# A change to a kernel

A Trainium2 kernel in raw Bass. Each change is traced through the code before it is run; then its result is given, and at the end why.

## The inputs

From the reference program:

~~~python
kernel_name = 'mk_hybrid_d1_jaxref_r8_ef65d2'
~~~

The reference program's inputs, by name, type and shape:

~~~text
L0_attn_a_x: float32 [4, 512, 128]
L0_attn_a_w_qkv: float32 [128, 384]
L0_attn_a_b_qkv: float32 [384]
L0_attn_a_w_proj: float32 [128, 128]
L0_attn_a_b_proj: float32 [128]
L0_attn_b_Wq: float32 [128, 128]
L0_attn_b_bq: float32 [128]
L0_attn_b_Wd: float32 [128, 32]
L0_attn_b_bd: float32 [32]
L0_attn_b_Wu: float32 [32, 256]
L0_attn_b_bu: float32 [256]
L0_attn_b_Wo: float32 [128, 128]
L0_attn_b_bo: float32 [128]
L0_ffn_wqkv: float32 [2, 128, 1536]
L0_ffn_q_scale: float32 [2, 64]
L0_ffn_k_scale: float32 [2, 64]
L0_ffn_wo: float32 [2, 512, 128]
L0_ffn_ln_g: float32 [2, 128]
L0_ffn_ln_b: float32 [2, 128]
L0_ffn_w1: float32 [2, 128, 682]
L0_ffn_b1: float32 [2, 682]
L0_ffn_w2: float32 [2, 341, 128]
L0_ffn_b2: float32 [2, 128]
~~~

## The kernel

This version passes the check below. Parts that the changes do not touch are left out, as marked.

~~~python
from contextlib import ExitStack
import numpy as np
import concourse.bass as bass
from concourse import mybir
F32 = mybir.dt.float32
F32R = mybir.dt.float32r
BF16 = mybir.dt.bfloat16
ACT = mybir.ActivationFunctionType
ALU = mybir.AluOpType
AX_X = mybir.AxisListType.X
P = 128
T = 512
NB = 2
BANKS = 8
HA, DA = 16, 8
# ... lines 16 to 21 left out
HW, DW, WIN = 8, 64, 64
PAIRS = HW // 2
TILES = T // P
LAYERS = 2
QK_SCALE = 8.0
HID = 341
# ... lines 28 to 43 left out
def constants():
# ... lines 45 to 52 left out
    half = np.arange(0, DW, 2, dtype=np.float32)
# ... lines 54 to 57 left out
    scale = base[None, :] ** ((t - T // 2) / np.float32(WIN // 2))[:, None]
    freqs, scale = (np.concatenate([a, a], -1) for a in (freqs, scale))
    cos, sin = np.cos(freqs), np.sin(freqs)
    sin = sin * np.where(np.arange(DW) < DW // 2, -1, 1)[None, :]
# ... lines 62 to 92 left out
def build(nc, a, out):
    x_d = a["L0_attn_a_x"]
    B = x_d.shape[0]
    with ExitStack() as top:
        def sb(name, shape, dt=F32, ctx=top):
            return ctx.enter_context(nc.sbuf_tensor(name, shape, dt))
        psum = top.enter_context(nc.psum_tensor("psum", [P, BANKS, T], F32))
        const = sb("const", [P, CONST_COLS])
        constb = sb("constb", [P, CONSTB_COLS], BF16)
        X = sb("X", [P, NB, T])
        Y = sb("Y", [P, NB, T])
        HH = sb("HH", [P, NB, T], F32R)
        HL = sb("HL", [P, NB, T], F32R)
        eps = sb("eps", [P, 1])
# ... lines 107 to 117 left out
        wo = sb("wo", [P, LAYERS, PAIRS, P])
        w1 = sb("w1", [P, LAYERS, 2 * HID])
        w2 = sb("w2", [P, LAYERS, 3, P])
        b1 = sb("b1", [P, LAYERS, 6])
        vecs = sb("vecs", [P, LAYERS, 3])
# ... lines 123 to 129 stand in the diff
        def cstb(name, lo=0, n=None):
            s, e = CONSTB[name]
            return constb[:, s + lo:e if n is None else s + lo + n]
        ident = cst("ident")
        def feed_forward_weights():
            pieces = []
# ... lines 136 to 143 stand in the diff
                    *((b1[0:w, layer, 3 * part + i:3 * part + i + 1],
                       row("L0_ffn_b1")[:, HID * part + lo:HID * part + lo + w].rearrange("a (p c) -> (a p) c", c=1))
                      for part in range(2) for i, (lo, w) in enumerate(HID_BLOCKS)),
                    (vecs[:, layer, 0:1], row("L0_ffn_ln_g").rearrange("a (p c) -> (a p) c", c=1)),
                    (vecs[:, layer, 1:2], row("L0_ffn_ln_b").rearrange("a (p c) -> (a p) c", c=1)),
                    (vecs[:, layer, 2:3], row("L0_ffn_b2").rearrange("a (p c) -> (a p) c", c=1)),
                ]
                for i, name in enumerate(("L0_ffn_q_scale", "L0_ffn_k_scale")):
# ... lines 152 to 154 left out
                    for half in range(2):
                        dst, src = at + 32 * half, 32 * (1 - half)
                        pieces.append((qks[:, 1, layer, dst:dst + 32], v[:, src:src + 32].to_broadcast([P, 32])))
            return pieces
        def wqkv_of(layer):
# ... lines 160 to 181 left out
        with block:
# ... lines 183 to 193 left out
            def _(sp):
                n = 0
                sp.dma_start(constb_f[:, :], a["constb"]).then_inc(s("tables"), 16)
                sp.wait_ge(s("minus"), 1)
                sp.dma_start(minus_ones[0], minus[:, :]).then_inc(s("loaded"), 16)
# ... lines 199 to 204 left out
                ):
                    sp.dma_start(dst, src).then_inc(s("loaded"), 16)
                    n += 16
                sp.wait_ge(s("loaded"), n)
# ... lines 209 to 215 stand in the diff
        g = Kept()
        g.psum, g.X, g.Y, g.eps, g.cst = psum, X, Y, eps, cst
        g.cstb, g.ident, g.x_d, g.wa, g.wpa = cstb, ident, x_d, wa, wpa
# ... lines 219 to 225 stand in the diff
            with ExitStack() as late:
                attention_a(nc, a, g, pair, late)
                feed_forward(nc, g, 0)
                attention_b(nc, g)
                feed_forward(nc, g, 1)
                store(nc, g, out, pair)
SHIFTED = [(slice(0, 64), slice(0, T), slice(0, T)), (slice(64, P), slice(1, T), slice(0, T - 1))]
def shift_high(nc, s, g, n, tag=""):
    for rows, to, of in SHIFTED:
        last = nc.vector.tensor_copy(g.HH[rows, n, to], g.Y[rows, n, of])
    last.then_inc(s(tag + "shift_high"), 1)
def shift_low(engine, wait_ge, s, g, n, tag="", one_at_a_time=False):
    wait_ge(s(tag + "shift_high"), 1)
    for i, (rows, to, of) in enumerate(SHIFTED):
        engine.tensor_tensor(g.HL[rows, n, to], g.Y[rows, n, of], g.HH[rows, n, to].bitcast(F32),
                             ALU.subtract).then_inc(s(tag + "shifted"), 1)
        if one_at_a_time:
            wait_ge(s(tag + "shifted"), i + 1)
def attention_a(nc, a, g, pair, late):
    psum, X, Y, ident = g.psum, g.X, g.Y, g.ident
    wa, wpa, bqk, bpa, x_d, parts_d = g.wa, g.wpa, g.bqk, g.bpa, g.x_d, g.parts_d
    OC = g.OC = late.enter_context(nc.sbuf_tensor("OC", [P, NB, 4, T], F32))
    with ExitStack() as ctx:
        def sb(name, shape, dt=F32):
            return ctx.enter_context(nc.sbuf_tensor(name, shape, dt))
# ... lines 251 to 254 left out
        def stack_up(sp, n, sem):
            for w, stack in ((0, QS), (1, KS)):
                slot = 0
                for first, last in RUNS:
# ... lines 259 to 261 left out
                    sp.dma_start(stack[DA * slot:DA * (slot + count), n, :, :], src).then_inc(sem, 16)
                    slot += count
            sp.dma_start(KS[GUARD_ROW:GUARD_ROW + 1, n, :, :], g.minus_ones).then_inc(sem, 16)
        with ExitStack() as prep:
# ... lines 266 to 276 left out
            with block:
# ... lines 278 to 287 left out
                def _(pool):
                    for i, stack in enumerate((QS, KS)):
                        rows = stack[64:P, :, :, :].rearrange("p n h t -> p (n h t)").bitcast(F32)
# ... lines 291 to 316 left out
                def _(act):
# ... lines 318 to 322 left out
                    for n in range(NB):
                        for w in range(2):
                            act.wait_ge(s("qk"), 2 * n + w + 1)
                            nc.scalar.activation(QF[:, n, w, :], psum[:, 4 * n + w, :], ACT.Identity,
                                                 bias=bqk[:, w:w + 1]).then_inc(s("qk_biased"), 1)
# ... lines 328 to 351 left out
                            nc.vector.tensor_copy(PRT[:, n, w, 1, :], R1[:, n, w, :]).then_inc(s("mid"), 1)
# ... lines 353 to 356 left out
        with ExitStack() as main:
            def sm(name, shape, dt=F32):
                return main.enter_context(nc.sbuf_tensor(name, shape, dt))
            PT = sm("PT", [P, 8, 4, T])
# ... lines 361 to 375 left out
            def bank(*use):
                return (0, 1, 7)[at[use] % 3]
# ... lines 378 to 383 left out
                    def take(*use):
                        if at[use] >= 3:
                            kind, i = ring[at[use] - 3]
                            pe.wait_ge(s("maxed" if kind == "tile" else "row_made"), i + 1)
                        return bank(*use)
# ... lines 389 to 506 left out
    g.wqkv_h = late.enter_context(nc.sbuf_tensor("wqkv_h", [P, LAYERS, 3 * T], F32R))
    g.wqkv_l = late.enter_context(nc.sbuf_tensor("wqkv_l", [P, LAYERS, 3 * T], F32R))
    with ExitStack() as tail:
# ... lines 510 to 512 left out
        RD = st("RD", [P, NB, 4, HA])
        OT = st("OT", [P, NB, 4, HA, DA])
        ON = st("ON", [P, NB, T])
# ... lines 516 to 595 left out
def variance_pe(nc, out, squared, mean):
    for t in range(4):
        last = nc.tensor.matmul(out[:, t:t + 1], squared[:, P * t:P * t + P], mean, start=True, stop=True)
    return last
def diagonals(nc, g, out, recip):
    return nc.vector.tensor_tensor(out, g.ident[:, None, :].to_broadcast([P, 4, P]),
                                   recip[:, :, None].to_broadcast([P, 4, P]), ALU.mult)
def norm_pe(nc, pe, s, g, b, tag=""):
    psum, X = g.psum, g.X
    for n in range(NB):
        pe.wait_ge(s(tag + "x_new"), n + 1)
        nc.tensor.matmul(psum[:, 4 * n, :], g.cst("center"), X[:, n, :], start=True, stop=True)\
          .then_inc(s(tag + "ln_centered"), 1)
    for n in range(NB):
        pe.wait_ge(s(tag + "ln_squared"), n + 1)
        variance_pe(nc, psum[:, 4 * n + 3, :], b["squared"][:, n, :], g.cst("mean")).then_inc(s(tag + "ln_var"), 1)
    for n in range(NB):
        pe.wait_ge(s(tag + "ln_diag"), n + 1)
        nc.tensor.matmul(psum[:, 4 * n + 1, :], g.cst("ones"), b["diag"][:, n, :, :].rearrange("p t c -> p (t c)"),
                         start=True, stop=True).then_inc(s(tag + "ln_spread"), 1)
def norm_act(nc, act, s, g, b, tag=""):
    psum, eps = g.psum, g.eps
    nc.scalar.preload_act_table_set(SQRT)
    for n in range(NB):
        act.wait_ge(s(tag + "ln_centered"), n + 1)
        nc.scalar.activation(b["squared"][:, n, :], psum[:, 4 * n, :], ACT.Square).then_inc(s(tag + "ln_squared"), 1)
# ... lines 622 to 625 left out
def norm_dve(nc, dve, s, g, b, dst, tag=""):
    psum = g.psum
    for n in range(NB):
        dve.wait_ge(s(tag + "ln_squared"), n + 1)
        nc.vector.tensor_copy(b["centered"][:, n, :], psum[:, 4 * n, :]).then_inc(s(tag + "ln_kept"), 1)
    for n in range(NB):
        dve.wait_ge(s(tag + "ln_sd"), n + 1)
        nc.vector.reciprocal(b["recip"][:, n, :], b["recip"][:, n, :]).then_inc(s(tag + "ln_recip"), 1)
        dve.wait_ge(s(tag + "ln_recip"), n + 1)
        diagonals(nc, g, b["diag"][:, n, :, :], b["recip"][:, n, :]).then_inc(s(tag + "ln_diag"), 1)
    for n in range(NB):
        dve.wait_ge(s(tag + "ln_kept"), n + 1)
        dve.wait_ge(s(tag + "ln_spread"), n + 1)
        nc.vector.tensor_tensor(dst[:, n, :], b["centered"][:, n, :], psum[:, 4 * n + 1, :], ALU.mult)\
          .then_inc(s(tag + "y_new"), 1)
def feed_forward_plan():
    tiles = LAYERS * NB * TILES
    plan = []
    def tile(k, *stages):
        if 0 <= k < tiles:
            plan.extend((stage, k) for stage in stages)
    def group(k, *stages):
        if k % TILES == TILES - 1 and 0 <= k < tiles:
# ... lines 649 to 667 stand in the diff
    HH, HL, wqkv_h, wqkv_l = g.HH, g.HL, g.wqkv_h, g.wqkv_l
    wo, w1, w2, b1, vecs = g.wo, g.w1, g.w2, g.b1, g.vecs
    GROUPS = LAYERS * NB
    TOTAL = GROUPS * TILES
    plan = feed_forward_plan()
    def place(k):
        return k // (NB * TILES), k // TILES % NB, k % TILES
    order = []
    for stage, i in plan:
        if stage == "project":
# ... lines 678 to 688 stand in the diff
        return at[kind, i] % BANKS
    FREED = {"q": ("sin_done", lambda i: 2 * i + 1), "k": ("sin_done", lambda i: 2 * i + 2),
# ... lines 691 to 699 stand in the diff
    with ExitStack() as ctx:
        def sb(name, shape, dt=F32):
# ... lines 702 to 724 stand in the diff
        s = Phase(nc, f"f{call}")
        block = nc.Block()
        with block:
            @block.sync
# ... lines 729 to 752 stand in the diff
                        k = i
# ... lines 754 to 784 stand in the diff
                    x = at[kind, i]
                    if x >= BANKS:
                        earlier, j = order[x - BANKS]
                        name, value = FREED[earlier]
                        pe.wait_ge(s(name), value(j))
                    return psum[:, x % BANKS, :]
                def project(k):
                    layer, n, t = place(k)
                    cols = slice(P * t, P * t + P)
                    if t == 0 and layer:
                        pe.wait_ge(s("shifted"), 2 * ((layer - 1) * NB + n) + 2)
# ... lines 796 to 799 left out
                    for w, kind in enumerate("qkv"):
                        dst = take(kind, k)
                        of = slice(T * w, T * w + T)
# ... lines 803 to 806 left out
                def turn(k):
                    pe.wait_ge(s("scaled"), k + 1)
                    for w, kind in enumerate(("turned_q", "turned_k")):
                        dst = take(kind, k)
# ... lines 811 to 814 left out
                def scores(k):
                    n, t = k // TILES, k % TILES
                    dst = [take("scores", 2 * k + w) for w in range(2)]
                    for w in range(2):
                        mask = cstb("mask_first" if t == 0 and w == 0 else "mask")
                        nc.tensor.matmul(dst[w].rearrange("p (c x) -> p c x", c=PAIRS), cstb("ident"),
                                         mask[:, None, :].to_broadcast([P, PAIRS, P]),
                                         start=True, stop=False, skip_group_check=True)
                    pe.wait_ge(s("qk_copied"), 2 * k + 2)
                    for turn_ in range(2):
                        for c in range(PAIRS):
                            for j in range(2):
                                w = (j + turn_) % 2
                                rows = slice(DW * j, DW * j + DW)
                                q = WIN * w
                                last = nc.tensor.matmul(
                                    dst[w][rows, P * c:P * c + P], QT[rows, k % 3, c, q:q + WIN],
                                    KT[rows, n % 2, c, P * t + q:P * t + q + P],
                                    start=False, stop=(c == PAIRS - 1), skip_group_check=True)
# ... lines 834 to 858 stand in the diff
                    elif stage == "turn":
                        turn(i)
                    elif stage == "scores":
                        scores(i)
                    elif stage == "turn_p":
# ... lines 864 to 869 stand in the diff
                        dst = take("wo", i)
                        for c in range(PAIRS):
                            last = nc.tensor.matmul(dst, wo[:, layer, c, :], OT[:, i % 2, c, :], start=(c == 0),
# ... lines 873 to 889 stand in the diff
                        for blk, (lo, w) in enumerate(HID_BLOCKS):
                            for kind, first in (("gate", HID), ("up", 0)):
                                nc.tensor.matmul(take(kind, 3 * i + blk)[0:w, :],
                                                 w1[:, layer, first + lo:first + lo + w],
                                                 mid[:, :], start=True, stop=True).then_inc(s(kind), 1)
                    elif stage == "w2":
                        layer = i // NB
                        dst = take("w2", i)
# ... lines 898 to 901 left out
                        last.then_inc(s("w2"), 1)
            @block.scalar
            def _(act):
                nc.scalar.preload_act_table_set(EXP_AND_LN)
                for stage, i in plan:
                    if stage == "project":
                        k = i
                        for w, kind in enumerate("qk"):
                            act.wait_ge(s("projected"), 3 * k + w + 1)
                            if k >= 2:
                                act.wait_ge(s("summed_squares"), k - 1)
# ... lines 913 to 922 stand in the diff
                        act.wait_ge(s("turned"), 2 * k + 1)
                        if k >= 3:
                            act.wait_ge(s("scores"), k - 2)
                        nc.scalar.activation(QT[:, k % 3, :, :],
                                             psum[:, bank("turned_q", k), :].rearrange("p (c x) -> p c x", c=PAIRS),
                                             ACT.Copy).then_inc(s("qk_copied"), 1)
                        act.wait_ge(s("turned"), 2 * k + 2)
                        nc.scalar.activation(KT[:, n % 2, :, WIN + P * t:WIN + P * t + P],
                                             psum[:, bank("turned_k", k), :].rearrange("p (c x) -> p c x", c=PAIRS),
                                             ACT.Copy).then_inc(s("qk_copied"), 1)
                    elif stage == "soften":
                        for u in (2 * i, 2 * i + 1):
                            act.wait_ge(s("maxed"), u + 1)
                            if u >= 4:
                                act.wait_ge(s("turned_p"), u - 3)
# ... lines 938 to 962 stand in the diff
                        act.wait_ge(s("raw"), 16)
                        nc.scalar.activation(wqkv_h[:, 1, cols], raw[:, cols], ACT.Copy).then_inc(s("weights_high"), 1)
                    elif stage == "center":
# ... lines 966 to 971 stand in the diff
                        for blk, (lo, w) in enumerate(HID_BLOCKS):
                            act.wait_ge(s("gate"), 3 * i + blk + 1)
                            nc.scalar.activation(gates[0:w, blk, :], psum[0:w, bank("gate", 3 * i + blk), :],
                                                 ACT.Gelu, bias=b1[0:w, layer, 3 + blk:4 + blk])\
                              .then_inc(s("gated"), 1)
                        nc.scalar.preload_act_table_set(EXP_AND_LN)
            @block.vector
            def _(dve):
                shift_high(nc, s, g, 1, "start_")
                for stage, i in plan:
                    if stage == "rope":
# ... lines 983 to 986 left out
                        for w, kind in enumerate("qk"):
                            dve.wait_ge(s("squared"), 2 * k + w + 1)
                            x = psum[:, bank(kind, k), :]
                            nc.vector.tensor_tensor(
                                A[:, k % 2, w, :].rearrange("p (h d) -> p h d", d=DW),
                                x.rearrange("p (h d) -> p h d", d=DW),
                                g.cos[:, layer, t, w, None, :].to_broadcast([P, HW, DW]), ALU.mult)
                            nc.vector.tensor_tensor(
                                BS[:, k % 2, w, :].rearrange("p (h s d) -> p h s d", s=2, d=DW // 2),
                                x.rearrange("p (h s d) -> p h s d", s=2, d=DW // 2)[:, :, ::-1, :],
# ... lines 997 to 1008 stand in the diff
                        for u in (2 * i, 2 * i + 1):
                            if u >= 4:
                                dve.wait_ge(s("exped"), u - 3)
# ... lines 1012 to 1049 stand in the diff
                          .then_inc(s("ln_done"), 1)
                    elif stage == "w1":
                        layer = i // NB
                        for blk, (lo, w) in enumerate(HID_BLOCKS):
                            dve.wait_ge(s("up"), 3 * i + blk + 1)
                            dve.wait_ge(s("gated"), 3 * i + blk + 1)
                            if i:
                                dve.wait_ge(s("w2"), i)
                            nc.vector.scalar_tensor_tensor(
                                out=hidden[0:w, blk, :], in0=psum[0:w, bank("up", 3 * i + blk), :],
                                scalar=b1[0:w, layer, blk:blk + 1], in1=gates[0:w, blk, :],
# ... lines 1061 to 1079 stand in the diff
    with ExitStack() as ctx:
        def sb(name, shape, dt=F32):
            return ctx.enter_context(nc.sbuf_tensor("b_" + name, shape, dt))
        first = ln_buffers(lambda name, *rest: sb("1" + name, *rest))
# ... lines 1084 to 1093 left out
        DEN = sb("DEN", [P, NB, 4, HA])
        OT = sb("OT", [P, NB, 4, HA, DA])
        ON = sb("ON", [P, NB, T])
# ... lines 1097 to 1100 left out
        with block:
            @block.gpsimd
            def _(pool):
                for n in range(NB):
                    nc.gpsimd.memset(LAT[32:33, n, :], 1.0).then_inc(s("ones"), 1)
                    pool.wait_ge(s("ones"), 2 * n + 1)
                    nc.gpsimd.memset(VT[:, n, :, P:P + HA], 1.0).then_inc(s("ones"), 1)
                    pool.wait_ge(s("ones"), 2 * n + 2)
            @block.tensor
            def _(pe):
                norm_pe(nc, pe, s, g, first)
                for n in range(NB):
                    pe.wait_ge(s("y_new"), n + 1)
# ... lines 1114 to 1151 left out
            def _(act):
                norm_act(nc, act, s, g, first)
                nc.scalar.preload_act_table_set(EXP_AND_LN)
                for n in range(NB):
                    act.wait_ge(s("latent"), n + 1)
                    nc.scalar.activation(LAT[0:32, n, :], psum[0:32, 4 * n + 1, :], ACT.Identity,
                                         bias=g.bd_b[:, 0:1]).then_inc(s("latent_ready"), 1)
# ... lines 1159 to 1231 left out
    psum, X, Y = g.psum, g.X, g.Y
# ... lines 1233 to 1277 left out
~~~

## The check

Each version is built for the chip and then run in the instruction-level simulator with its race detector on. The run must end, and the outputs must be finite and agree with the reference within bounds. A version can fail by a data race, a semaphore race, a deadlock, NaN or inf, wrong values, a read of memory that it has not written, or a refusal by the build. The simulator fills memory that was never written with NaN and refuses most reads of bytes that still belong to an earlier tile.

## Change 1, to the kernel above

~~~diff
--- before.py
+++ after.py
@@ -123,7 +123,7 @@
         qks = sb("qks", [P, 2, LAYERS, 2 * DW])
         cos = sb("cos", [P, LAYERS, TILES, 2, DW])
         sin = sb("sin", [P, LAYERS, TILES, 2, DW])
-        minus_half = sb("minus_half", [P, 2 * HW])
+        tiny = sb("tiny", [P, 2 * HW])
         def cst(name, lo=0, n=None):
             s, e = CONST[name]
             return const[:, s + lo:e if n is None else s + lo + n]
@@ -136,8 +136,10 @@
             for layer in range(LAYERS):
                 def row(name):
                     return a[name][layer:layer + 1]
+                by_head = row("L0_ffn_wo").rearrange("a (cc c j d) n -> c d (a cc) j n", cc=2, c=2, j=2)
                 pieces += [
-                    (wo[:, layer, :, :], row("L0_ffn_wo").rearrange("a (c p) n -> p (a c) n", p=P)),
+                    *((wo[DW * c:DW * c + DW, layer, 2 * cc:2 * cc + 2, :], by_head[c, :, cc])
+                      for c in range(2) for cc in range(2)),
                     (w1[:, layer, :], row("L0_ffn_w1").rearrange("a p n -> (a p) n")),
                     (w2[:, layer, 0:2, :], row("L0_ffn_w2")[:, 0:256, :].rearrange("a (c p) n -> p (a c) n", p=P)),
                     (w2[0:HID - 256, layer, 2, :], row("L0_ffn_w2")[:, 256:HID, :].rearrange("a p n -> (a p) n")),
@@ -209,7 +211,7 @@
             @block.gpsimd
             def _(pool):
                 nc.gpsimd.memset(eps[:, :], LN_EPS).then_inc(s("eps"), 1)
-                nc.gpsimd.memset(minus_half[:, :], -0.5).then_inc(s("eps"), 1)
+                nc.gpsimd.memset(tiny[:, :], 1e-24).then_inc(s("eps"), 1)
                 pool.wait_ge(s("eps"), 2)
         s.close()
         casting.close()
@@ -219,7 +221,7 @@
         g.bqk, g.bpa, g.wq_b, g.bq_b, g.wd_b, g.bd_b = bqk, bpa, wq_b, bq_b, wd_b, bd_b
         g.wu_b, g.wo_b, g.bo_b, g.wo, g.w1 = wu_b, wo_b, bo_b, wo, w1
         g.w2, g.b1, g.vecs, g.qks, g.feed_forward_weights = w2, b1, vecs, qks, feed_forward_weights
-        g.HH, g.HL, g.wqkv_of, g.cos, g.sin, g.minus_half = HH, HL, wqkv_of, cos, sin, minus_half
+        g.HH, g.HL, g.wqkv_of, g.cos, g.sin, g.tiny = HH, HL, wqkv_of, cos, sin, tiny
         g.tables_and_weights_b = tables_and_weights_b
         g.parts_d, g.minus_ones = parts_d, minus_ones
         with nc.Fori(0, B // NB) as pair:
@@ -649,19 +651,20 @@
             plan.extend((stage, k // TILES) for stage in stages)
     for step in range(tiles + 6):
         tile(step, "project", "rope")
+        tile(step - 3, "turn_o")
+        group(step - 4, "w1")
         tile(step - 1, "turn")
+        group(step - 3, "wo")
         tile(step - 2, "turn_p")
-        group(step - 3, "center", "var")
+        group(step - 4, "w2")
         if step < 3:
             plan.append(("split", step))
         tile(step - 1, "scores")
-        group(step - 3, "deviation")
+        group(step - 3, "center")
         tile(step - 1, "soften")
         tile(step, "scale")
-        tile(step - 1, "weigh")
         tile(step - 2, "sums")
-        group(step - 2, "wo")
-        group(step - 4, "w1", "w2")
+        group(step - 3, "var")
     return plan
 def feed_forward(nc, g, call):
     psum, Y, eps, cst, cstb = g.psum, g.Y, g.eps, g.cst, g.cstb
@@ -678,11 +681,11 @@
             order += [("q", i), ("k", i), ("v", i)]
         elif stage == "turn":
             order += [("turned_q", i), ("turned_k", i)]
-        elif stage in ("turn_p", "scores"):
+        elif stage in ("turn_p", "scores", "sums"):
             order += [(stage, 2 * i), (stage, 2 * i + 1)]
         elif stage == "w1":
             order += [(kind, 3 * i + blk) for blk in range(3) for kind in ("gate", "up")]
-        elif stage in ("sums", "wo", "center", "var", "deviation", "w2"):
+        elif stage in ("turn_o", "wo", "center", "var", "w2"):
             order += [(stage, i)]
     at = {x: i for i, x in enumerate(order)}
     def bank(kind, i):
@@ -691,9 +694,9 @@
              "v": ("v_copied", lambda i: i + 1),
              "turned_q": ("qk_copied", lambda i: 2 * i + 1), "turned_k": ("qk_copied", lambda i: 2 * i + 2),
              "scores": ("exped", lambda i: i + 1), "turn_p": ("p_copied", lambda i: i + 1),
-             "sums": ("o_copied", lambda i: i + 1), "wo": ("y_mid", lambda i: i + 1),
-             "center": ("ln_kept", lambda i: i + 1), "var": ("ln_var_kept", lambda i: i + 1),
-             "deviation": ("ln_scaled", lambda i: i + 1), "gate": ("gated", lambda i: i + 1),
+             "sums": ("divided", lambda i: i + 1), "turn_o": ("o_copied", lambda i: i + 1),
+             "wo": ("y_mid", lambda i: i + 1), "center": ("ln_scaled", lambda i: i + 1),
+             "var": ("ln_log", lambda i: i + 1), "gate": ("gated", lambda i: i + 1),
              "up": ("hidden", lambda i: i + 1), "w2": ("y_new", lambda i: i + 1)}
     def moved(k):
         return sum(16 if i % TILES == 0 else 32 for i in range(k % 4, k + 1, 4))
@@ -702,23 +705,24 @@
             return ctx.enter_context(nc.sbuf_tensor(f"f{call}_{name}", shape, dt))
         SQ = sb("SQ", [P, 2, 2, T])
         SS = sb("SS", [P, 2, 2 * HW])
+        LN = sb("LN", [P, 2, 2 * HW])
         RN = sb("RN", [P, 2, 2 * HW])
         A = sb("A", [P, 2, 2, T])
         BS = sb("BS", [P, 2, 2, T])
         QT = sb("QT", [P, 3, PAIRS, P])
         KT = sb("KT", [P, 2, PAIRS, WIN + T])
-        V = sb("V", [P, 4, T])
-        VS = sb("VS", [P, 4, T])
+        V = sb("V", [P, 4, HW, DW + 1])
+        VS = sb("VS", [P, 4, HW, DW + 1])
         NM = sb("NM", [P, 4, PAIRS])
-        DEN = sb("DEN", [P, 4, PAIRS])
         PW = sb("PW", [P, 4, PAIRS, P])
         PT = sb("PT", [P, 4, PAIRS, P])
+        RD = sb("RD", [P, 4, PAIRS])
+        ON = sb("ON", [P, 4, PAIRS, DW])
         OT = g.OC
         mid = sb("mid", [P, T])
-        centered = sb("centered", [P, T])
         ln_squared = sb("ln_squared", [P, T])
-        ln_diag = sb("ln_diag", [P, TILES, P])
-        LR = sb("LR", [P, 2, TILES])
+        ln_log = sb("ln_log", [P, T])
+        LR = sb("LR", [P, T])
         gates = sb("gates", [P, 3, T])
         hidden = sb("hidden", [P, 3, T])
         raw = sb("raw", [P, 3 * T]) if call == 0 else None
@@ -729,24 +733,26 @@
             def _(sp):
                 if call == 0:
                     sp.dma_start(raw[:, :], g.wqkv_of(1)).then_inc(s("raw"), 16)
-                sp.wait_ge(s("zeroed"), 2)
+                sp.wait_ge(s("zeroed"), 3)
                 for stage, k in plan:
-                    if stage == "sums":
-                        continue
                     if stage == "turn":
                         sp.wait_ge(s("v_copied"), k + 1)
                         if k >= 4:
                             sp.wait_ge(s("sums"), k - 3)
-                        sp.dma_start(VS[WIN:P, k % 4, :], V[0:WIN, k % 4, :]).then_inc(s(f"moved{k % 4}"), 16)
+                        sp.dma_start(VS[WIN:P, k % 4, :, :], V[0:WIN, k % 4, :, :]).then_inc(s(f"moved{k % 4}"), 16)
                         if k % TILES:
-                            sp.dma_start(VS[0:WIN, k % 4, :], V[WIN:P, (k - 1) % 4, :])\
+                            sp.dma_start(VS[0:WIN, k % 4, :, :], V[WIN:P, (k - 1) % 4, :, :])\
                               .then_inc(s(f"moved{k % 4}"), 16)
                 for slot in range(4):
                     sp.wait_ge(s(f"moved{slot}"), moved(TOTAL - 4 + slot))
             @block.gpsimd
             def _(pool):
                 nc.gpsimd.memset(KT[:, :, :, 0:WIN], 0.0).then_inc(s("zeroed"), 1)
-                nc.gpsimd.memset(VS[0:WIN, :, :], 0.0).then_inc(s("zeroed"), 1)
+                nc.gpsimd.memset(VS[0:WIN, :, :, :], 0.0).then_inc(s("zeroed"), 1)
+                nc.gpsimd.memset(V[:, :, :, DW:DW + 1], 1.0).then_inc(s("zeroed"), 1)
+                pool.wait_ge(s("zeroed"), 3)
+                nc.gpsimd.memset(mid[64:P, 0:1], 0.0).then_inc(s("mid_zero"), 1)
+                pool.wait_ge(s("mid_zero"), 1)
                 shift_low(nc.gpsimd, pool.wait_ge, s, g, 1, "start_", True)
                 for stage, i in plan:
                     if stage == "scale":
@@ -754,31 +760,37 @@
                         pool.wait_ge(s("sin_done"), 2 * k + 2)
                         nc.gpsimd.tensor_tensor(A[:, k % 2, :, :], A[:, k % 2, :, :], BS[:, k % 2, :, :], ALU.add)\
                             .then_inc(s("rotated"), 1)
-                        pool.wait_ge(s("clipped"), k + 1)
-                        if k >= 2:
-                            pool.wait_ge(s("scaled"), k - 1)
-                        nc.gpsimd.tensor_tensor(RN[:, k % 2, :], SS[:, k % 2, :], g.minus_half[:, :], ALU.pow)\
-                            .then_inc(s("norm"), 1)
                         pool.wait_ge(s("norm"), k + 1)
                         pool.wait_ge(s("rotated"), k + 1)
                         x = A[:, k % 2, :, :].rearrange("p w (h d) -> p (w h) d", d=DW)
                         nc.gpsimd.tensor_tensor(x, x, RN[:, k % 2, :, None].to_broadcast([P, 2 * HW, DW]), ALU.mult)\
                             .then_inc(s("scaled"), 1)
-                    elif stage == "weigh":
-                        for u in (2 * i, 2 * i + 1):
-                            pool.wait_ge(s("den_recip"), u + 1)
-                            nc.gpsimd.tensor_tensor(PW[:, u % 4, :, :], PW[:, u % 4, :, :],
-                                                    DEN[:, u % 4, :, None].to_broadcast([P, PAIRS, P]), ALU.mult)\
-                                .then_inc(s("weighed"), 1)
                     elif stage == "split" and call == 0:
                         cols = slice(T * i, T * i + T)
                         pool.wait_ge(s("weights_high"), i + 1)
                         nc.gpsimd.tensor_tensor(wqkv_l[:, 1, cols], raw[:, cols], wqkv_h[:, 1, cols].bitcast(F32),
                                                 ALU.subtract).then_inc(s("weights_low"), 1)
-                    elif stage == "var":
-                        pool.wait_ge(s("ln_var_kept"), i + 1)
-                        nc.gpsimd.tensor_tensor(LR[:, 1, :], LR[:, 0, :], g.minus_half[:, 0:TILES], ALU.pow)\
-                            .then_inc(s("ln_recip"), 1)
+                    elif stage == "wo":
+                        n = i % NB
+                        pool.wait_ge(s("y_mid"), i + 1)
+                        if i:
+                            pool.wait_ge(s("up"), 3 * i)
+                        else:
+                            pool.wait_ge(s("mid_zero"), 1)
+                        nc.gpsimd.tensor_copy(mid[0:64, :], Y[0:64, n, :]).then_inc(s("shifted_mid"), 1)
+                        pool.wait_ge(s("shifted_mid"), 2 * i + 1)
+                        nc.gpsimd.tensor_copy(mid[64:P, 1:T], Y[64:P, n, 0:T - 1]).then_inc(s("shifted_mid"), 1)
+                        if i:
+                            nc.gpsimd.memset(mid[64:P, 0:1], 0.0).then_inc(s("mid_zero"), 1)
+                            pool.wait_ge(s("mid_zero"), i + 1)
+                        pool.wait_ge(s("shifted_mid"), 2 * i + 2)
+                    elif stage == "w2" and i // NB < LAYERS - 1:
+                        n = i % NB
+                        pool.wait_ge(s("y_new"), i + 1)
+                        for half, (rows, to, of) in enumerate(SHIFTED):
+                            nc.gpsimd.tensor_tensor(HL[rows, n, to], Y[rows, n, of], HH[rows, n, to].bitcast(F32),
+                                                    ALU.subtract).then_inc(s("shifted"), 1)
+                            pool.wait_ge(s("shifted"), 2 * i + half + 1)
             @block.tensor
             def _(pe):
                 def take(kind, i):
@@ -834,25 +846,35 @@
                     last.then_inc(s("scores"), 1)
                 def turn_p(k):
                     for u in (2 * k, 2 * k + 1):
-                        pe.wait_ge(s("weighed"), u + 1)
+                        pe.wait_ge(s("exped"), u + 1)
                         dst = take("turn_p", u)
                         for c in range(PAIRS):
                             last = nc.tensor.transpose(dst[:, P * c:P * c + P], PW[:, u % 4, c, :], g.ident)
                         last.then_inc(s("turned_p"), 1)
                 def sums(k):
-                    dst = take("sums", k).rearrange("p (c x) -> p c x", c=PAIRS)
-                    pe.wait_ge(s(f"moved{k % 4}"), moved(k))
                     for w, values in ((0, VS), (1, V)):
                         u = 2 * k + w
+                        if w == 0:
+                            pe.wait_ge(s(f"moved{k % 4}"), moved(k))
                         pe.wait_ge(s("p_copied"), u + 1)
+                        dst = take("sums", u)[:, 0:PAIRS * (DW + 1)].rearrange("p (c x) -> p c x", c=PAIRS)
                         for c in range(PAIRS):
                             for j in range(2):
                                 last = nc.tensor.matmul(
-                                    dst[DW * j:DW * j + DW, c, WIN * w:WIN * w + WIN],
-                                    values[:, k % 4, DW * (2 * c + j):DW * (2 * c + j) + DW],
-                                    PT[:, u % 4, c, WIN * j:WIN * j + WIN], start=True, stop=True)
-                    last.then_inc(s("sums"), 1)
-                pe.wait_ge(s("zeroed"), 2)
+                                    dst[WIN * j:WIN * j + WIN, c, :], PT[:, u % 4, c, WIN * j:WIN * j + WIN],
+                                    values[:, k % 4, 2 * c + j, :], start=True, stop=True)
+                        last.then_inc(s("sums"), 1)
+                def turn_o(k):
+                    dst = take("turn_o", k).rearrange("p (cc j w q) -> p cc j w q", cc=2, j=2, w=2)
+                    for w in range(2):
+                        u = 2 * k + w
+                        pe.wait_ge(s("divided"), u + 1)
+                        for cc in range(2):
+                            last = nc.tensor.transpose(dst[:, cc, :, w, :],
+                                                       ON[:, u % 4, 2 * cc:2 * cc + 2, :].rearrange("p c d -> p (c d)"),
+                                                       g.ident)
+                    last.then_inc(s("turned_o"), 1)
+                pe.wait_ge(s("zeroed"), 3)
                 for stage, i in plan:
                     if stage == "project":
                         project(i)
@@ -864,6 +886,8 @@
                         turn_p(i)
                     elif stage == "sums":
                         sums(i)
+                    elif stage == "turn_o":
+                        turn_o(i)
                     elif stage == "wo":
                         layer = i // NB
                         pe.wait_ge(s("o_copied"), TILES * (i + 1))
@@ -873,17 +897,14 @@
                                                     stop=(c == PAIRS - 1))
                         last.then_inc(s("wo"), 1)
                     elif stage == "center":
-                        pe.wait_ge(s("shifted_mid"), i + 1)
+                        pe.wait_ge(s("shifted_mid"), 2 * i + 2)
+                        pe.wait_ge(s("mid_zero"), i + 1)
                         nc.tensor.matmul(take("center", i), cst("center"), mid[:, :], start=True, stop=True)\
                           .then_inc(s("center"), 1)
                     elif stage == "var":
                         pe.wait_ge(s("ln_squared"), i + 1)
-                        variance_pe(nc, take("var", i), ln_squared, cst("mean")).then_inc(s("var"), 1)
-                    elif stage == "deviation":
-                        pe.wait_ge(s("ln_diag"), i + 1)
-                        nc.tensor.matmul(take("deviation", i), cst("ones"),
-                                         ln_diag[:, :, :].rearrange("p t c -> p (t c)"), start=True, stop=True)\
-                          .then_inc(s("deviation"), 1)
+                        nc.tensor.matmul(take("var", i), cst("ones"), ln_squared[:, :], start=True, stop=True)\
+                          .then_inc(s("var"), 1)
                     elif stage == "w1":
                         layer = i // NB
                         pe.wait_ge(s("ln_done"), i + 1)
@@ -913,10 +934,12 @@
                             nc.scalar.activation(SQ[:, k % 2, w, :], psum[:, bank(kind, k), :], ACT.Square)\
                               .then_inc(s("squared"), 1)
                         act.wait_ge(s("projected"), 3 * k + 3)
-                        if k >= 3:
-                            act.wait_ge(s("sums"), k - 2)
-                        nc.scalar.activation(V[:, k % 4, :], psum[:, bank("v", k), :], ACT.Copy)\
-                          .then_inc(s("v_copied"), 1)
+                        if k >= 4:
+                            act.wait_ge(s("sums"), 2 * (k - 3))
+                            act.wait_ge(s(f"moved{(k - 3) % 4}"), moved(k - 3))
+                        nc.scalar.activation(V[:, k % 4, :, 0:DW],
+                                             psum[:, bank("v", k), :].rearrange("p (h d) -> p h d", d=DW),
+                                             ACT.Copy).then_inc(s("v_copied"), 1)
                     elif stage == "turn":
                         k = i
                         n, t = k // TILES, k % TILES
@@ -938,25 +961,33 @@
                             for c in range(PAIRS):
                                 last = nc.scalar.activation(PW[:, u % 4, c, :],
                                                             psum[:, bank("scores", u), P * c:P * c + P], ACT.Exp,
-                                                            bias=NM[:, u % 4, c:c + 1],
-                                                            accum_out=DEN[:, u % 4, c:c + 1])
+                                                            bias=NM[:, u % 4, c:c + 1])
                             last.then_inc(s("exped"), 1)
+                    elif stage == "scale":
+                        k = i
+                        act.wait_ge(s("clipped"), k + 1)
+                        nc.scalar.activation(LN[:, k % 2, :], SS[:, k % 2, :], ACT.Ln).then_inc(s("log"), 1)
+                        act.wait_ge(s("log"), k + 1)
+                        if k >= 2:
+                            act.wait_ge(s("scaled"), k - 1)
+                        nc.scalar.activation(RN[:, k % 2, :], LN[:, k % 2, :], ACT.Exp, scale=-0.5)\
+                          .then_inc(s("norm"), 1)
                     elif stage == "turn_p":
                         for u in (2 * i, 2 * i + 1):
                             act.wait_ge(s("turned_p"), u + 1)
                             if u >= 4:
-                                act.wait_ge(s("sums"), (u - 4) // 2 + 1)
+                                act.wait_ge(s("sums"), u - 3)
                             nc.scalar.activation(PT[:, u % 4, :, :],
                                                  psum[:, bank("turn_p", u), :].rearrange("p (c x) -> p c x", c=PAIRS),
                                                  ACT.Copy).then_inc(s("p_copied"), 1)
-                    elif stage == "sums":
+                    elif stage == "turn_o":
                         k = i
                         m, t = k // TILES, k % TILES
-                        act.wait_ge(s("sums"), k + 1)
+                        act.wait_ge(s("turned_o"), k + 1)
                         if m >= 2:
                             act.wait_ge(s("wo"), m - 1)
                         nc.scalar.activation(OT[:, m % 2, :, P * t:P * t + P],
-                                             psum[:, bank("sums", k), :].rearrange("p (c x) -> p c x", c=PAIRS),
+                                             psum[:, bank("turn_o", k), :].rearrange("p (c x) -> p c x", c=PAIRS),
                                              ACT.Copy).then_inc(s("o_copied"), 1)
                     elif stage == "split" and call == 0:
                         cols = slice(T * i, T * i + T)
@@ -966,6 +997,14 @@
                         act.wait_ge(s("center"), i + 1)
                         nc.scalar.activation(ln_squared[:, :], psum[:, bank("center", i), :], ACT.Square)\
                           .then_inc(s("ln_squared"), 1)
+                    elif stage == "var":
+                        act.wait_ge(s("var"), i + 1)
+                        nc.scalar.activation(ln_log[:, :], psum[:, bank("var", i), :], ACT.Ln,
+                                             scale=1.0 / P, bias=eps[:, 0:1]).then_inc(s("ln_log"), 1)
+                        act.wait_ge(s("ln_log"), i + 1)
+                        if i:
+                            act.wait_ge(s("ln_scaled"), i)
+                        nc.scalar.activation(LR[:, :], ln_log[:, :], ACT.Exp, scale=-0.5).then_inc(s("ln_recip"), 1)
                     elif stage == "w1":
                         layer = i // NB
                         nc.scalar.preload_act_table_set(GELU)
@@ -997,12 +1036,12 @@
                                 g.sin[:, layer, t, w, :].rearrange("p (s d) -> p s d", s=2)[:, None, :, :]
                                  .to_broadcast([P, HW, 2, DW // 2]), ALU.mult).then_inc(s("sin_done"), 1)
                         if k >= 2:
-                            dve.wait_ge(s("norm"), k - 1)
+                            dve.wait_ge(s("log"), k - 1)
                         nc.vector.tensor_reduce(SS[:, k % 2, :],
                                                 SQ[:, k % 2, :, :].rearrange("p w (h d) -> p (w h) d", d=DW),
                                                 AX_X, ALU.add).then_inc(s("summed_squares"), 1)
                         dve.wait_ge(s("summed_squares"), k + 1)
-                        nc.vector.tensor_scalar(SS[:, k % 2, :], SS[:, k % 2, :], 1e-24, None, ALU.max)\
+                        nc.vector.tensor_tensor(SS[:, k % 2, :], SS[:, k % 2, :], g.tiny[:, :], ALU.max)\
                           .then_inc(s("clipped"), 1)
                     elif stage == "soften":
                         dve.wait_ge(s("scores"), i + 1)
@@ -1012,38 +1051,27 @@
                             nc.vector.tensor_reduce(
                                 NM[:, u % 4, :], psum[:, bank("scores", u), :].rearrange("p (c x) -> p c x", c=PAIRS),
                                 AX_X, ALU.max, negate=True).then_inc(s("maxed"), 1)
-                    elif stage == "weigh":
+                    elif stage == "sums":
                         for u in (2 * i, 2 * i + 1):
-                            dve.wait_ge(s("exped"), u + 1)
-                            nc.vector.reciprocal(DEN[:, u % 4, :], DEN[:, u % 4, :]).then_inc(s("den_recip"), 1)
+                            x = psum[:, bank("sums", u), 0:PAIRS * (DW + 1)].rearrange("p (c x) -> p c x", c=PAIRS)
+                            dve.wait_ge(s("sums"), u + 1)
+                            nc.vector.reciprocal(RD[:, u % 4, :], x[:, :, DW]).then_inc(s("den_recip"), 1)
+                            dve.wait_ge(s("den_recip"), u + 1)
+                            if u >= 4:
+                                dve.wait_ge(s("turned_o"), u // 2 - 1)
+                            nc.vector.tensor_tensor(ON[:, u % 4, :, :], x[:, :, 0:DW],
+                                                    RD[:, u % 4, :, None].to_broadcast([P, PAIRS, DW]), ALU.mult)\
+                              .then_inc(s("divided"), 1)
                     elif stage == "wo":
                         n = i % NB
                         dve.wait_ge(s("wo"), i + 1)
                         nc.vector.tensor_tensor(Y[:, n, :], Y[:, n, :], psum[:, bank("wo", i), :], ALU.add)\
                           .then_inc(s("y_mid"), 1)
-                        dve.wait_ge(s("y_mid"), i + 1)
-                        if i:
-                            dve.wait_ge(s("up"), 3 * i)
-                        nc.vector.tensor_copy(mid[0:64, :], Y[0:64, n, :])
-                        nc.vector.tensor_copy(mid[64:P, 1:T], Y[64:P, n, 0:T - 1])
-                        nc.vector.memset(mid[64:P, 0:1], 0.0).then_inc(s("shifted_mid"), 1)
-                    elif stage == "center":
-                        dve.wait_ge(s("ln_squared"), i + 1)
-                        nc.vector.tensor_copy(centered[:, :], psum[:, bank("center", i), :]).then_inc(s("ln_kept"), 1)
                     elif stage == "var":
-                        dve.wait_ge(s("var"), i + 1)
-                        if i:
-                            dve.wait_ge(s("ln_recip"), i)
-                        nc.vector.tensor_scalar(LR[:, 0, :], psum[:, bank("var", i), 0:TILES], eps[:, 0:1], None,
-                                                ALU.add).then_inc(s("ln_var_kept"), 1)
-                    elif stage == "deviation":
+                        layer = i // NB
                         dve.wait_ge(s("ln_recip"), i + 1)
-                        diagonals(nc, g, ln_diag[:, :, :], LR[:, 1, :]).then_inc(s("ln_diag"), 1)
-                        layer = i // NB
-                        dve.wait_ge(s("ln_kept"), i + 1)
-                        dve.wait_ge(s("deviation"), i + 1)
-                        nc.vector.scalar_tensor_tensor(out=mid[:, :], in0=centered[:, :], scalar=vecs[:, layer, 0:1],
-                                                       in1=psum[:, bank("deviation", i), :],
+                        nc.vector.scalar_tensor_tensor(out=mid[:, :], in0=psum[:, bank("center", i), :],
+                                                       scalar=vecs[:, layer, 0:1], in1=LR[:, :],
                                                        op0=ALU.mult, op1=ALU.mult).then_inc(s("ln_scaled"), 1)
                         dve.wait_ge(s("ln_scaled"), i + 1)
                         nc.vector.tensor_scalar(mid[:, :], mid[:, :], vecs[:, layer, 1:2], None, ALU.add)\
@@ -1061,19 +1089,17 @@
                                 op0=ALU.add, op1=ALU.mult).then_inc(s("hidden"), 1)
                     elif stage == "w2":
                         layer, n = i // NB, i % NB
+                        x = psum[:, bank("w2", i), :]
                         dve.wait_ge(s("w2"), i + 1)
-                        nc.vector.scalar_tensor_tensor(out=Y[:, n, :], in0=psum[:, bank("w2", i), :],
-                                                       scalar=vecs[:, layer, 2:3], in1=Y[:, n, :],
-                                                       op0=ALU.add, op1=ALU.add).then_inc(s("y_new"), 1)
                         if layer < LAYERS - 1:
-                            dve.wait_ge(s("y_new"), i + 1)
                             for rows, to, of in SHIFTED:
-                                last = nc.vector.tensor_copy(HH[rows, n, to], Y[rows, n, of])
-                            last.then_inc(s("shift_high"), 1)
-                            dve.wait_ge(s("shift_high"), i + 1)
-                            for rows, to, of in SHIFTED:
-                                nc.vector.tensor_tensor(HL[rows, n, to], Y[rows, n, of], HH[rows, n, to].bitcast(F32),
-                                                        ALU.subtract).then_inc(s("shifted"), 1)
+                                nc.vector.scalar_tensor_tensor(out=HH[rows, n, to], in0=x[rows, of],
+                                                               scalar=vecs[rows, layer, 2:3], in1=Y[rows, n, of],
+                                                               op0=ALU.add, op1=ALU.add).then_inc(s("high"), 1)
+                            dve.wait_ge(s("high"), 2 * i + 2)
+                        nc.vector.scalar_tensor_tensor(out=Y[:, n, :], in0=x, scalar=vecs[:, layer, 2:3],
+                                                       in1=Y[:, n, :], op0=ALU.add, op1=ALU.add)\
+                          .then_inc(s("y_new"), 1)
         s.close()
 def attention_b(nc, g):
     psum, X, Y, cst, ident = g.psum, g.X, g.Y, g.cst, g.ident
~~~

### Trace

1. The hunks in order.
 - `minus_half` becomes `tiny` [P,16], memset to 1e-24.
 - `wo` is filled by four permuted DMAs per layer instead of one.
 - The plan gains `turn_o`, loses `weigh` and `deviation`, and moves `w1`, `w2`, `wo`, `center` and `var`.
 - The bank order has two `sums` entries per tile plus `turn_o`. FREED changes for `sums`, `turn_o`, `center` and `var`.
 - LN, RD, ON and `ln_log` are new, V and VS get 65 columns per head, and LR is [P,T]. `centered`, `ln_diag` and DEN go.
 - SP: V moves with the ones column, after `zeroed` 3.
 - Pool: ones memset, `mid` shift, HL of layer 0. Both `pow` steps go.
 - PE: `sums` gives queries by dims, `turn_o` transposes back, and `var` uses ones.
 - ACT: rsqrt by Ln and Exp, V copy waits, `accum_out` removed.
 - DVE: max with `tiny`, division, layer norm without `centered`, HH straight from PSUM.

2. Head layout first. `by_head` reads row 64·(4cc+2c+j)+d, so `wo[64c+d, layer, 2cc+j]` holds head 4cc+2c+j. `turn_p` gives PT columns (j,q) for pair c, and `sums` writes `dst[WIN*j:WIN*j+WIN, c, :]` with head `2*c+j`, so ON is [(j q), c, d]. `turn_o` transposes pairs 2cc and 2cc+1. Output partition is 64c'+d and the columns are `cc, j, w, q`, which is head 2(2cc+c')+j. ACT copies (cc j) as c and (w q) as token into OT. The two permutations agree, and the matmul over `wo[:, layer, c, :]` sums every head once.

3. Denominator. V[...,64] is 1.0 by `memset(V[:, :, :, DW:DW+1], 1.0)`, and ACT writes only `0:DW`. VS[64:128] copies the column, and VS[0:64] copies it for k%4≠0. Slot 0 keeps zeros there, always at t=0, where `mask_first` masks those keys. RD is 1/x[:,:,64], of shape [P,4]. Each output of 65 columns has start and stop set, so the bank-wide clearing of has_written bits, which the Trainium skill's PSUM page describes, spoils nothing, as nothing accumulates. 4·65=260 columns fit the bank.

4. SP still waits `sums` ≥ k-3 although `sums` now counts 2 per tile. At k=5 it waits 2, while VS slot 1 is read by u=2, which needs 3. Is there a race? SP also waits `v_copied` ≥ 6. That copy comes after ACT's `wait_ge(s("sums"), 2 * (k - 3))`, which is 4 at k=5. In general 2k-6 ≥ 2k-7. At k=4 both give enough, and at k=15 ACT has waited 24 against a need of 23. The ordering comes through ACT.

5. V reuse at project k. PE readers of tile k-4 end at 2(k-3), which is waited. The DMA of tile k-3 reads V[64:128] of slot (k-4)%4, and `moved(k-3)` covers it at its full count. Tile k-4's own DMA was waited for by PE before its sums. PE's w=1 read of V follows the `moved` wait of w=0, itself after `v_copied`.

6. The ring of 8 banks. Ordinary step s has q,k,v,o,tq,tk,tp,tp,sc,sc,su,su. Eight back: q and k need the previous turn (`qk_copied`), v and o need the previous turn_p, tq and tk the previous scores (`exped`), tp the previous sums (`divided`). Scores need q and k of this step (`sin_done`), su0 needs v, su1 needs o. All of these are freed by stages already earlier in each engine's list.
 Step 6 has wo after tk, center after sc, var last. wo←su0 of step 5, tp0←su1, tp1←q(6), sc0←k(6), sc1←v(6), center←o, su←tq,tk, var←wo (`y_mid`). None waits ahead.
 Step 7 has 19 entries: gate0←center(0) (`ln_scaled`, DVE at step 6), up0 and gate1←su of step 6, up1←var (`ln_log`), gate2 and up2←q,k(7), tq←v, tk←o, tp←gate0,up0, w2←gate1, sc←up1,gate2, su←up2,tq. Step 8: q←tk(6), turn_o←w2 (`y_new`). Start: at step 1 scores←q,k(0); at step 2 tp1←scores 0, softened at step 1. Tail: at step 18 var←o(14); at step 19 w2←center(3). No cycle.

7. Cross-engine cycles. Pool at step 6 waits `y_mid` before scale(6). That needs PE wo, after turn(5), whose `scaled` 6 came at step 5, and `o_copied` 4 from ACT turn_o(3), which stands before. ACT center waits PE center, then Pool's shift. ACT scale(k) waits only DVE rope(k) and Pool scale(k-2). Project(8) waits `shifted` 2 and project(12) waits 4; Pool supplies these at steps 7 and 11.

8. `mid`. Column 0 of rows 64..127 is zeroed by the starting memset and re-zeroed for i≥1 after `up` ≥ 3i, when both gate and up matmuls have read it. `mid_zero` is i+1 and `shifted_mid` 2i+2 at center, equal to PE's waits: 1 and 2 at i=0, 4 and 8 at i=3. Each cross-queue reader waits a semaphore.

9. HH and HL. Do the HH writes race the projections? DVE waits `w2` i+1, after those projections in PE order. `high` reaches 2 then 4 before Y is overwritten, and Pool's wait on `y_new` thus covers HH too. HL comes from the same sum. Operands x, vecs, Y and HH all start at 0 or 64 together, one PSUM input each.

10. Norms. Ln then Exp with -0.5 gives SS^(-1/2). LN and RN waits: SS rewritten after `log` k-1, RN after `scaled` k-1. `tiny` is written in an earlier block. Layer norm: ones sum the squares of 128 features, `scale=1.0 / P` with eps follows, and LR is broadcast on every partition. The center bank is read by ACT, then by DVE after `ln_recip`, never at once. LR rewrite waits `ln_scaled` i. The exp error on the Trainium skill's ScalarE page, up to 165 ULP, is near 1e-5 relative, small. Both functions share the EXP_AND_LN set, restored after Gelu.

11. ON, PT, PW. ON slot for u=4 waits `turned_o` 1 and for u=31 waits 14, which is tile 13. PT for u waits `sums` u-3. RD and ON are separated by `den_recip`. OT waits `wo` m-1. All slots have their last reader covered.

12. Legality. `turn_o` gives a three-dimensional fp32 output [P,2,64] with a two-dimensional input; 128 elements on each side, one bank. Whether the builder compares shapes is not printed. Space grows by about 4.4 KB (ON 4096, `ln_log` 2048, LR 2016, LN and V/VS 384, less 4096); the total cannot be formed from left-out lines. Unseen uses of `minus_half` cannot be judged.

13. Weighing: no printed line leads to a race, cycle or wrong value. The riskiest new access is the DMA into VS under the stale count `k - 3`, closed by `act.wait_ge(s("sums"), 2 * (k - 3))` before `v_copied`. The transpose output's shape is the remaining doubt. A pass is expected.

Verdict before the run: it passes the check (chance of passing: 80 in 100).

### Result

The version passed the check. It also gave the right result on a Trainium2 chip.

## Why change 1 passed

A near version deadlocked:

~~~text
DeadlockException: Deadlock detected!
simulate(): machine quiescent with 16 timeline(s) still parked — deadlock:
  core 0 I-1861: parked on SemWait { wait: SyncWait { sync_type: semaphore, id: 171, ant_name: Some("f0_v_copied"), wait_mode: sem_ge_imm, wait_value: Some(9), wait_reg: None }, receive_overhead_ns: 0 }
  core 0 I-1960: parked on SemWait { wait: SyncWait { sync_type: semaphore, id: 188, ant_name: Some("f0_y_new"), wait_mode: sem_ge_imm, wait_value: Some(1), wait_reg: None }, receive_overhead_ns: 35 }
[cut]
~~~

From that version to this one:

~~~diff
--- before.py
+++ after.py
@@ -652,18 +652,18 @@
     for step in range(tiles + 6):
         tile(step, "project", "rope")
-        group(step - 5, "w2")
         tile(step - 3, "turn_o")
-        group(step - 4, "center")
+        group(step - 4, "w1")
         tile(step - 1, "turn")
+        group(step - 3, "wo")
         tile(step - 2, "turn_p")
-        group(step - 4, "var")
+        group(step - 4, "w2")
         if step < 3:
             plan.append(("split", step))
         tile(step - 1, "scores")
-        group(step - 3, "wo")
+        group(step - 3, "center")
         tile(step - 1, "soften")
         tile(step, "scale")
         tile(step - 2, "sums")
-        group(step - 4, "w1")
+        group(step - 3, "var")
     return plan
 def feed_forward(nc, g, call):
~~~

The fragile place is the hand-over between layers. Tile 8 is the first of layer 1, and PE's `project` holds `pe.wait_ge(s("shifted"), 2 * ((layer - 1) * NB + n) + 2)`, so it waits for 2. Pool's `w2` branch raises `shifted` twice, after `y_new` 1. DVE raises `y_new` only after PE's own `w2` matmuls for group 0. PE runs its queue in plan order, so `w2` of group 0 must stand before `project` 8.

Here `group(step - 4, "w2")` puts it at step 7 and `project` 8 at step 8. Group 1 has `w2` at step 11, and `project` 12 wants 4 at step 12.

The near version had `group(step - 5, "w2")`, behind `tile(step, "project", "rope")`. Group 0's `w2` thus came at step 8, after `project` 8, and PE waited for work behind itself.

The message fits. `f0_y_new` at 1 is likely Pool in its `w2` branch. `f0_v_copied` at 9 is likely SP at turn 8, whose V copy needs the projection that never ran. PE's own parked wait is not in the printed part.

The deciding rule comes from the code: a wait must not depend on an instruction later in the same queue.

The trace in hindsight. The forecast was right. Step 7 decided it with "Project(8) waits `shifted` 2 and project(12) waits 4; Pool supplies these at steps 7 and 11", though it left out that PE's own `w2` feeds Pool, the link that broke in the near version. The bank recount holds: 15 entries in step 6, 19 in step 7, with w2←gate1 and var←wo. The 4448 bytes of growth and the counts 24 against 23 hold too. The result settles step 12's doubts: the build took the `turn_o` transpose shape, the space sufficed, and no unseen use of `minus_half` broke it. Step 12 was one that rested on left-out lines.

To carry over. When a software-pipelined plan is reordered, take each wait at a layer boundary and follow its producers back across engines. Check that none of them stands later in the waiting engine's own queue, using the first tile of the next layer.
